# A change to a kernel

A Trainium2 kernel in raw Bass. Each change is traced through the code before it is run; then its result is given, and at the end why.

## The inputs

From the reference program:

~~~python
kernel_name = 'mk_prb_d1_jaxref_r4_55c6e7'
~~~

The reference program's inputs, by name, type and shape:

~~~text
L0_attn_hidden_states: float32 [4, 2048, 256]
L0_attn_Wq: float32 [256, 256]
L0_attn_Wk: float32 [256, 256]
L0_attn_Wv: float32 [256, 256]
L0_attn_conv_q: float32 [256, 4]
L0_attn_conv_k: float32 [256, 4]
L0_attn_conv_v: float32 [256, 4]
L0_attn_W_init: float32 [1, 16, 16, 16]
L0_attn_ln_gamma: float32 [16]
L0_attn_ln_beta: float32 [16]
L0_attn_Wg: float32 [256, 256]
L0_attn_Wo: float32 [256, 256]
L0_ffn_Wr: float32 [256, 16]
L0_ffn_br: float32 [16]
L0_ffn_W1: float32 [16, 256, 256]
L0_ffn_b1: float32 [16, 256]
L0_ffn_g1: float32 [16, 256]
L0_ffn_be1: float32 [16, 256]
L0_ffn_W2: float32 [16, 256, 256]
L0_ffn_b2: float32 [16, 256]
~~~

## The kernel

This version passes the check below. Parts that the changes do not touch are left out, as marked.

~~~python
from contextlib import ExitStack
import concourse.bass as bass
from concourse import mybir
F32 = mybir.dt.float32
F16 = mybir.dt.float16
I32 = mybir.dt.int32
ALU = mybir.AluOpType
ACT = mybir.ActivationFunctionType
X = mybir.AxisListType.X
P = 128
B, L, D = 4, 2048, 256
H, DK = 16, 16
NCH = L // P
W = B * P
NT = B * NCH
E, HID = 16, 256
SCALE_W = 64.0
UNSCALE = 1.0 / SCALE_W
EPS = 1e-5
EPS_NORM = 1e-12
SLOT_TILES = 144
GRP = 4
ZROWS = SLOT_TILES // NCH
MAGIC = 1597463007.0
PLACES = 16
ATT = 20
STEPS = 20
LINKS_F = 16
class Signal:
    def __init__(self, sem, per):
        self.sem, self.per = sem, per
    def at(self, i, k):
        return i * self.per + k
    def wait(self, eng, i, k):
        eng.wait_ge(self.sem, i * self.per + k)
    def wait_before(self, eng, i, back, k):
        if isinstance(i, int):
            if i - back < 0:
                return
        eng.wait_ge(self.sem, (i - back) * self.per + k if isinstance(i, int) else i * self.per + (k - back * self.per))
class Landed:
    def __init__(self, sems):
        self.sems = sems
    def sem(self, i):
        return self.sems[i % len(self.sems)]
    def wait(self, eng, i):
        eng.wait_ge(self.sem(i), 16 * (i // len(self.sems) + 1))
    def wait_before(self, eng, i, back):
        if i >= back:
            self.wait(eng, i - back)
    def wait_all(self, eng, count):
        for n, s in enumerate(self.sems):
# ... lines 53 to 57 left out
class Chain:
    def __init__(self, eng, sem, step, passed=None):
        self.eng, self.sem, self.step, self.i, self.n, self.passed = eng, sem, step, 0, 0, passed
# ... lines 61 to 65 left out
    def wait(self, next_apart=False):
        self.eng.wait_ge(self.sem, self.i * self.step + self.n)
        if next_apart:
            apart(self.eng, self.passed)
    def link(self, ins):
        self.count(ins)
# ... lines 72 to 85 stand in the diff
    xsort = nc.dram_tensor("xsort", (SLOT_TILES * P, 2 * D), F16, kind="Internal").ap()
    ctx = ExitStack()
    with ctx:
        def sb(name, shape, dt=F32, c=ctx):
            return c.enter_context(nc.sbuf_tensor(name, shape, dt))
        def sem(name, c=ctx):
            return c.enter_context(nc.semaphore(name))
        ident = sb("ident", [P, P])
# ... lines 94 to 96 left out
        attention(nc, a, sb, sem, ident, logits, xsort, xrows)
        mid = ExitStack()
        with mid:
# ... lines 100 to 106 left out
            experts(nc, a, sb, sem, ident, xsort, *kept)
        combine(nc, a, sb, sem, wts, slots)
def attention(nc, a, sb_, sem_, ident, logits, xsort, xrows):
    ctx = ExitStack()
    with ctx:
        def sb(name, shape, dt=F32):
            return sb_(name, shape, dt, ctx)
        def sem(name):
            return sem_(name, ctx)
        def sig(name, per):
            return Signal(sem(name), per)
        wh = sb("wh", [P, 4, 2, D], F16)
        wl = sb("wl", [P, 4, 2, D], F16)
        wo = sb("wo", [P, 2, D])
        rh = sb("rh", [P, 2, E], F16)
        rl = sb("rl", [P, 2, E], F16)
        taps = sb("taps", [P, 6, 4])
        gam = sb("gam", [P, 1])
        bet = sb("bet", [P, 1])
        br = sb("br", [P, E])
# ... lines 127 to 134 stand in the diff
        blank = sb("blank", [P, 2 * D], F16)
        raw = sb("raw", [P, B * 2, 32])
        sm = [sb(f"sm{n}", [P, B * 2, 32]) for n in range(2)]
        xs = [sb(f"xs{n}", [P, B, D]) for n in range(2)]
        stats = sb("stats", [P, B, 6])
        mv = sb("mv", [P, B, 2])
        var = sb("var", [P, B])
# ... lines 142 to 145 left out
        xT = [sb(f"xT{n}", [P, 4, W], F16) for n in range(3)]
        pre = sb("pre", [P, 6, B, P + 3])
        acc = [sb(f"acc{n}", [P, 2, W]) for n in range(2)]
        qt = [sb(f"qt{n}", [P, 2, W]) for n in range(2)]
        kt = sb("kt", [P, 2, W])
# ... lines 151 to 157 stand in the diff
        epsq = [sb(f"epsq{n}", [P, B * H]) for n in range(3)]
        ta = sb("ta", [P, B * H])
        tt = sb("tt", [P, B * H])
        ga = sb("ga", [P, B * H], I32)
        rk = sb("rk", [P, B * H])
        gate = [sb(f"gate{n}", [P, 2, W]) for n in range(3)]
        sc = [sb(f"sc{n}", [P, 4, 3, 64]) for n in range(2)]
        oc = [sb(f"oc{n}", [P, 2, W]) for n in range(2)]
        osq = sb("osq", [P, 2, W])
        tb = sb("tb", [P, B * H])
# ... lines 168 to 175 stand in the diff
        banks = [ctx.enter_context(nc.psum_tensor(f"bank{n}", [P, W], F32)) for n in range(3)]
# ... lines 177 to 183 stand in the diff
            @block.sync
            def _(sp):
                for dst, src in ((ident[:], a["ident"]), (taps[:], a["taps"]), (gam[:], a["gam"]), (bet[:], a["bet"]), (br[:], a["br"]),
                                 (causal[:], a["cmask"][:, 0:64]), (bdmask[:], a["bdmask"]), (parity[:], a["parity"]), (wo[:], a["wat"][4])):
                    sp.dma_start(dst, src).then_inc(loaded, 16)
                for r in range(4):
                    rows = slice(32 * r, 32 * r + 32)
                    sp.dma_start(raw[rows, :, :].rearrange("p (b h) c -> p b h c", h=2), a["winit"][rows, :, :, rows]).then_inc(loaded, 16)
# ... lines 192 to 196 left out
                sp.wait_ge(loaded, 13 * 16)
            @block.scalar
            def _(act):
                for m in range(4):
                    act.wait_ge(loaded_w[m % 2], 16 * (m // 2 + 1))
                    act.activation(wh[:, m, :, :].rearrange("p h n -> p (h n)"), wf[m % 2][:, 0, :], ACT.Copy,
                                   scale=SCALE_W).then_inc(split_h, 1)
                act.wait_ge(loaded_r, 16)
                act.activation(rh[:].rearrange("p h n -> p (h n)"), wr32[:, 0, 0:2 * E], ACT.Copy, scale=SCALE_W).then_inc(split_h, 1)
# ... lines 206 to 212 stand in the diff
                    v.scalar_tensor_tensor(out=wl[:, m, :, :].rearrange("p h n -> p (h n)"), in0=wf[m % 2][:, 0, :],
                                           scalar=SCALE_W, in1=wh[:, m, :, :].rearrange("p h n -> p (h n)"),
                                           op0=ALU.mult, op1=ALU.subtract).then_inc(split_l, 1)
                dve.wait_ge(split_h, 5)
                dve.wait_ge(loaded_r, 16)
                v.scalar_tensor_tensor(out=rl[:].rearrange("p h n -> p (h n)"), in0=wr32[:, 0, 0:2 * E], scalar=SCALE_W,
                                       in1=rh[:].rearrange("p h n -> p (h n)"), op0=ALU.mult, op1=ALU.subtract).then_inc(split_l, 1)
# ... lines 220 to 235 stand in the diff
            def _(pool):
# ... lines 237 to 243 stand in the diff
        xt_in = landed("xt_in", 3)
        s_var, s_root, s_nb, s_xn, s_xh, s_xl = (sig("var_ok", 1), sig("root_ok", 1), sig("nb_ok", 1), sig("xn_ok", 4),
                                                 sig("xh_ok", 1), sig("xl_ok", 1))
        s_lg, s_lge = sig("logit_mm", 1), sig("logit_ok", 1)
        s_proj, s_p, s_tap, s_g = sig("proj_mm", 8), sig("pre_ok", 6), sig("tap_ok", 6), sig("gate_ok", 2)
        s_conv, s_hist, s_silu = sig("conv_ok", 6), sig("hist_ok", 1), sig("silu_ok", 3)
        s_qsq, s_ksq, s_km, s_sum, s_epsq, s_ta, s_rk = (sig("qsq_ok", 1), sig("ksq_ok", 1), sig("km_ok", 4), sig("sum_mm", 1),
                                                        sig("epsq_ok", 1), sig("ta_ok", 1), sig("rk_chain", 11))
        s_kT, s_kn, s_vT, s_vp, s_vbd = sig("kT_mm", 2), sig("kn_ok", 2), sig("vT_mm", 2), sig("vp_ok", 2), sig("vbd_ok", 4)
# ... lines 253 to 258 stand in the diff
            out = []
            for s in range(STEPS):
                for p in range(PLACES):
                    for place, name, rate in pieces:
                        if rate == 1 and place % PLACES == p:
                            i = s - place // PLACES
                        elif rate == 2 and place % (PLACES // 2) == p % (PLACES // 2):
                            i = (s * PLACES + p - place) // (PLACES // 2)
                        else:
                            continue
                        if 0 <= i < NCH:
# ... lines 270 to 286 stand in the diff
        def wait_bank(eng, name, i):
            n = turn[name, i]
            if n >= 3:
                before, j = users[n - 3]
                signal, k = freed[before]
                signal.wait(eng, j, k)
                if before[0] == "p":
                    s_p.wait(eng, j, k)
        xt_order = sequence([(9, "route", 2), (A - 6, "att", 1)])
        xt_turn = {at: n for n, at in enumerate(xt_order)}
# ... lines 297 to 300 left out
        block = ctx.enter_context(nc.Block())
        @block.sync
        def _(sp):
            def load(j):
# ... lines 305 to 310 left out
            def load_columns(use):
                def f(i):
                    n = xt_turn[use, i]
                    xr_out.wait(sp, i)
                    if n >= 3:
                        used, j = xt_order[n - 3]
                        (s_lg if used == "route" else s_proj).wait(sp, j, 1 if used == "route" else 8)
                    sp.dma_start_transpose(xT[n % 3][:], xrows[i]).then_inc(xt_in.sem(n), 16)
                return f
            def store_at(i):
                s_at.wait(sp, i, 2)
                sp.dma_start(a["attn_rows"][:, i * P:(i + 1) * P, :].rearrange("b t c -> t b c"), at[:]).then_inc(at_out.sem(i), 16)
            def blank_slots(i):
# ... lines 324 to 330 stand in the diff
        @block.vector
        def _(dve):
            v = nc.vector
            c_n, c_conv, c_k, c_o = Chain(dve, chain_n, 8), Chain(dve, chain_conv, 12), Chain(dve, s_rk.sem, 11), Chain(dve, s_ro.sem, 11)
            def moments(j):
# ... lines 336 to 346 left out
                v.tensor_scalar(var[:], mv[:, :, 1], EPS, None, ALU.add).then_inc(s_var.sem, 1)
# ... lines 348 to 357 left out
            def conv(pair):
                def f(i):
                    c_conv.start(i, 4 * pair)
                    c = acc[pair % 2]
                    for j in range(3):
                        if j:
                            c_conv.wait()
                        for o in range(2):
# ... lines 366 to 370 left out
                            ins = v.scalar_tensor_tensor(out=y, in0=pre[:, blk, :, j:j + P], scalar=taps[:, blk, j:j + 1],
                                                         in1=y, op0=ALU.mult, op1=ALU.add)
# ... lines 373 to 378 left out
                        s_conv.wait(dve, i, 6)
                        v.tensor_copy(pre[:, :, :, 0:3].rearrange("p k b t -> p (k b) t"),
                                      pre[:, :, :, P:P + 3].rearrange("p k b t -> p (k b) t")).then_inc(s_hist.sem, 1)
# ... lines 382 to 397 stand in the diff
                inverse_sqrt(nc, c_k, rk[:], ta[:], tt[:], ga[:])
                c_k.end()
            def values(i):
                for n in range(2):
# ... lines 402 to 405 left out
                    v.tensor_tensor(vp[:, 2 * n:2 * n + 2, :].rearrange("p b (h k) -> p (b h) k", k=DK),
                                    bank(f"vT{n}", i)[:].rearrange("p (h k) -> p h k", k=DK),
                                    rk[:, 2 * n * H:(2 * n + 2) * H][:, :, None].to_broadcast([P, 2 * H, DK]),
                                    ALU.mult).then_inc(s_vp.sem, 1)
            def mask_scores(t):
                def f(i):
                    s_s.wait(dve, i, t + 1)
                    s_cross.wait(dve, i, t + 1)
                    if t < 2:
                        s_o.wait_before(dve, i, 1, 7 + t)
                    else:
                        s_o.wait(dve, i, t - 1)
                    v.tensor_tensor(sc[t % 2][:, :, 0:3:2, :], sbank[:, :, 0:192].rearrange("p r (k s) -> p r k s", s=64)[:, :, 0:3:2, :],
                                    causal[:, None, None, :].to_broadcast([P, 4, 2, 64]), ALU.mult).then_inc(s_sc.sem, 1)
                return f
            def accumulate(i):
                s_u.wait(dve, i, 1)
# ... lines 423 to 434 stand in the diff
                    s_R.wait(dve, i, o + 1)
                    s_wo.wait_before(dve, i, 1, 2)
                    v.scalar_tensor_tensor(out=og[:, o, :], in0=oc[i % 2][:, o, :], scalar=gam[:], in1=bank(f"R{o}", i)[:],
                                           op0=ALU.mult, op1=ALU.mult).then_inc(s_t.sem, 1)
                for o in range(2):
                    s_t.wait(dve, i, o + 1)
                    v.scalar_tensor_tensor(out=og[:, o, :], in0=og[:, o, :], scalar=bet[:], in1=gate[i % 3][:, o, :],
                                           op0=ALU.add, op1=ALU.mult).then_inc(s_og.sem, 1)
            work = {"moments": moments, "bias": bias, "logit": logit, "km": key_masks, "rk": key_norm, "v": values,
                    "raw": accumulate, "ro": out_norm, "og": scale}
            work.update({f"c{n}": conv(n) for n in range(3)})
# ... lines 446 to 453 stand in the diff
            def high(j):
                s_xn.wait(act, j, 4)
                xr_out.wait_before(act, j, 2)
                act.activation(xhl[j % 2][:, :, 0, :], xn[:], ACT.Copy).then_inc(s_xh.sem, 1)
            def evac(blk):
                def f(i):
                    s_proj.wait(act, i, blk + 1)
                    s_hist.wait_before(act, i, 1, 1)
                    src = bank(f"p{blk}", i)[:].rearrange("p (b t) -> p b t", b=B)
                    act.activation(pre[:, blk, :, 3:], src, ACT.Copy, scale=UNSCALE).then_inc(s_p.sem, 1)
                    if blk < 2:
                        s_silu.wait_before(act, i, 1, 3)
                    elif blk >= 4:
                        s_silu.wait(act, i, 1)
                    act.activation(acc[blk // 2 % 2][:, blk % 2, :].rearrange("p (b t) -> p b t", b=B), src, ACT.Copy,
# ... lines 469 to 471 left out
                def f(i):
                    s_proj.wait(act, i, 7 + h)
                    s_og.wait_before(act, i, 3, 2)
                    act.activation(gate[i % 3][:, h, :], bank(f"g{h}", i)[:], ACT.Copy, scale=UNSCALE).then_inc(s_g.sem, 1)
                return f
            def silu(pair):
                def f(i):
                    s_conv.wait(act, i, 2 * pair + 2)
                    if pair == 0:
                        s_o.wait_before(act, i, 2, 8)
                    if pair == 1:
                        s_kT.wait_before(act, i, 1, 2)
                        s_km.wait_before(act, i, 1, 4)
                    if pair == 2:
                        s_vT.wait_before(act, i, 1, 2)
                    act.activation((qt[i % 2], kt, vt)[pair][:], acc[pair % 2][:], ACT.Silu).then_inc(s_silu.sem, 1)
                return f
            def query_squares(i):
# ... lines 490 to 492 left out
            def key_squares(i):
# ... lines 494 to 497 left out
                def f(i):
                    s_kT.wait(act, i, n + 1)
                    s_u.wait_before(act, i, 1, 1)
                    act.activation(kn[:, 2 * n:2 * n + 2, :].rearrange("p b c -> p (b c)"), bank(f"kT{n}", i)[:], ACT.Copy).then_inc(s_kn.sem, 1)
                return f
            def spread(i):
                s_vp.wait(act, i, 2)
                s_o.wait_before(act, i, 1, 8)
                for s in range(2):
                    for e in range(2):
                        src = vp[64 * s:64 * s + 64, :, :].rearrange("p b (k e v) -> p (b k) e v", e=2, v=DK)[:, :, e, :]
                        dst = vbd[64 * e:64 * e + 64, :, s, :, 16 * e:16 * e + 16]
                        act.activation(dst, src.rearrange("p (b k) v -> p b k v", b=B), ACT.Copy).then_inc(s_vbd.sem, 1)
            def cross(t):
                def f(i):
                    s_s.wait(act, i, t + 1)
                    if t < 2:
                        s_o.wait_before(act, i, 1, 7 + t)
                    else:
                        s_o.wait(act, i, t - 1)
                    act.activation(sc[t % 2][:, :, 1, :], sbank[:, :, 64:128], ACT.Copy).then_inc(s_cross.sem, 1)
                return f
            def out(b):
                def f(i):
                    s_o.wait(act, i, 2 * b + 2)
                    src = obank[:, 0:256].rearrange("p (h t) -> p h t", h=2)
                    if b == 0:
                        s_t.wait_before(act, i, 2, 2)
                        s_vm.wait_before(act, i, 1, 1)
# ... lines 527 to 553 stand in the diff
            def root(j):
                s_var.wait(pool, j, 1)
                s_xn.wait_before(pool, j, 2, 4)
                pool.tensor_tensor(rstd[j % 2][:], var[:], half[:], ALU.pow).then_inc(s_root.sem, 1)
            def normal(j):
# ... lines 559 to 562 left out
                for b in range(B):
                    pool.tensor_scalar(xn[:, b, :], xs[j % 2][:, b, :], rstd[j % 2][:, b:b + 1], nbias[j % 2][:, b:b + 1],
                                       ALU.mult, ALU.add).then_inc(s_xn.sem, 1)
# ... lines 566 to 570 left out
            def state(i):
                s_raw.wait(pool, i, 1)
                s_o.wait_before(pool, i, 1, 8)
                pool.tensor_tensor(sm[(i + 1) % 2][:], raw[:], pmask[:, None, :].to_broadcast([P, B * 2, 32]), ALU.mult).then_inc(s_sm.sem, 1)
            work = {"root": root, "normal": normal, "low": low, "state": state}
# ... lines 576 to 578 left out
        def _(pe):
            mm = nc.tensor.matmul
            def route(j):
# ... lines 582 to 584 left out
                for b in range(B):
                    cols = slice(b * P, (b + 1) * P)
                    n = 0
                    for part, w in ((0, rh), (0, rl), (2, rh)):
                        for h in range(2):
                            last = mm(out[:, b * E:(b + 1) * E], x[:, part + h, cols], w[:, h, :], start=n == 0, stop=n == 5)
                            n += 1
                last.then_inc(s_lg.sem, 1)
            def project(blk):
                name = f"p{blk}" if blk < 6 else f"g{blk - 6}"
                def f(i):
# ... lines 596 to 601 left out
                    for w, part in ((wh, 0), (wl, 0), (wh, 2)):
                        for h in range(2):
                            last = mm(bank(name, i)[:], w[:, m, h, o * P:(o + 1) * P], x[:, part + h, :], start=n == 0, stop=n == 5)
                            n += 1
                    last.then_inc(s_proj.sem, 1)
                return f
            def flip_keys(n):
                def f(i):
                    s_silu.wait(pe, i, 2)
                    wait_bank(pe, f"kT{n}", i)
                    for b in range(2):
                        for h in range(2):
                            last = nc.tensor.transpose(bank(f"kT{n}", i)[:, b * 256 + h * P:b * 256 + (h + 1) * P],
                                                       kt[:, h, (2 * n + b) * P:(2 * n + b + 1) * P], ident[:])
                    last.then_inc(s_kT.sem, 1)
                return f
            def sums(i):
                s_qsq.wait(pe, i, 1)
# ... lines 620 to 630 stand in the diff
                    wait_bank(pe, f"vT{n}", i)
                    for b in range(2):
                        for h in range(2):
                            last = mm(bank(f"vT{n}", i)[:, b * 256 + h * P:b * 256 + (h + 1) * P],
                                      vt[:, h, (2 * n + b) * P:(2 * n + b + 1) * P], centre[:], start=True, stop=True)
                    last.then_inc(s_vT.sem, 1)
                return f
            def scores(t):
                def f(i):
# ... lines 640 to 645 left out
                    else:
                        s_sc.wait(pe, i, t)
                        s_cross.wait(pe, i, t)
# ... lines 649 to 655 stand in the diff
            def outputs(t):
                def f(i):
                    b, h = divmod(t, 2)
# ... lines 659 to 669 left out
                    for r in range(4):
                        rows = slice(32 * r, 32 * r + 32)
                        mm(o[rows, h * P:(h + 1) * P], sm[i % 2][rows, 2 * b + h, :], qt[i % 2][rows, h, b * P:(b + 1) * P],
                           start=True, stop=False, skip_group_check=True)
                    s = sc[t % 2]
                    for r in range(4):
                        rows = slice(32 * r, 32 * r + 32)
                        mm(o[rows, h * P:(h + 1) * P], vbd[:, b, 0, 4 * h + r, :], s[:, r, 0:2, :].rearrange("p k s -> p (k s)"),
                           start=False, stop=False, skip_group_check=True)
                    for r in range(4):
                        rows = slice(32 * r, 32 * r + 32)
                        last = mm(o[rows, h * P + 64:(h + 1) * P], vbd[:, b, 1, 4 * h + r, :], s[:, r, 2, :],
                                  start=False, stop=True, skip_group_check=True)
                    last.then_inc(s_o.sem, 1)
                return f
            def update(i):
                s_kn.wait(pe, i, 2)
                s_vp.wait(pe, i, 2)
                wait_bank(pe, "u", i)
                for b in range(B):
                    for h in range(2):
                        for r in range(4):
                            cols = slice(h * P + 32 * r, h * P + 32 * r + 32)
                            last = mm(bank("u", i)[32 * r:32 * r + 32, (2 * b + h) * 32:(2 * b + h + 1) * 32], kn[:, b, cols], vp[:, b, cols],
                                      start=True, stop=True)
                last.then_inc(s_u.sem, 1)
# ... lines 696 to 718 stand in the diff
                    wait_bank(pe, f"wo{n}", i)
                    for b in range(2):
                        for h in range(2):
                            last = mm(bank(f"wo{n}", i)[:, b * 256:(b + 1) * 256], og[:, h, (2 * n + b) * P:(2 * n + b + 1) * P], wo[:, h, :],
# ... lines 723 to 732 stand in the diff
                work[name](i)
def routing(nc, a, sb_, sem_, xsort, xrows, logits, wts, slots, eid, w1h, w1l, w2h, w2l, brow, ones3):
    ctx = ExitStack()
    with ctx:
        def sb(name, shape, dt=F32):
            return sb_(name, shape, dt, ctx)
        def sem(name):
            return sem_(name, ctx)
        prob = sb("prob", [P, NT, E])
        work = sb("work", [P, NT, E])
        pick = [sb(f"pick{n}", [P, NT, E]) for n in range(2)]
        scan = [sb(f"scan{n}", [P, NT, E]) for n in range(2)]
        top = sb("top", [P, 2, NT])
        col = sb("col", [P, NT])
# ... lines 747 to 763 left out
        bank = ctx.enter_context(nc.psum_tensor("rank_bank", [P, 4, 512], F32))
# ... lines 765 to 771 left out
        NC = 2 * E // 2
        def chunk(m):
            src = a["w1"] if m < NC // 2 else a["w2"]
# ... lines 775 to 777 left out
        with nc.Block() as block:
            @block.sync
            def _(sp):
# ... lines 781 to 797 left out
            def _(act):
                act.wait_ge(r_max, 1)
                act.activation(work[:], work[:], ACT.Exp).then_inc(r_exp, 1)
                for m in range(NC):
                    act.wait_ge(w_in[m % 2], 16 * (m // 2 + 1))
                    act.activation(chunk(m)[1][0], stage[m % 2][:], ACT.Copy, scale=SCALE_W).then_inc(w_hi, 1)
            @block.vector
            def _(dve):
# ... lines 806 to 881 left out
            def _(pe):
                pe.wait_ge(r_mask, 1)
                for n, lhs in enumerate((tri, ones)):
                    for k in range(2):
                        last = nc.tensor.matmul(bank[:, 2 * n + k, :], lhs[:], both[:, 32 * k:32 * k + 32, :].rearrange("p t e -> p (t e)"),
                                                start=True, stop=True)
                last.then_inc(r_rank, 1)
# ... lines 889 to 901 left out
def experts(nc, a, sb_, sem_, ident, xsort, eid, w1h, w1l, w2h, w2l, brow, ones3):
    ctx = ExitStack()
    with ctx:
        def sb(name, shape, dt=F32):
            return sb_(name, shape, dt, ctx)
        def sem(name):
            return sem_(name, ctx)
# ... lines 909 to 922 left out
        g1 = sb("g1", [P, 2, E])
        be1 = sb("be1", [P, 2, E])
        def banks(name):
            return [ctx.enter_context(nc.psum_tensor(f"{name}{n}", [P, 512], F32)) for n in range(2)]
        hb, tb, yb = banks("hb"), banks("tb"), banks("yb")
        def sig(name, per):
            return Signal(sem(name), per)
# ... lines 930 to 969 left out
            def _(pool):
                def gelu_low(u, par):
                    f_glh.wait(pool, u, 1)
                    f_y.wait_before(pool, u, 2, 1)
                    pool.tensor_tensor(gll[par][:], gl[par][:], glh[par][:], ALU.subtract).then_inc(f_gll.sem, 1)
                run(pool, [(4, gelu_low)])
# ... lines 976 to 1054 left out
        def sb(name, shape, dt=F32):
            return sb_(name, shape, dt, ctx)
        def sem(name):
            return sem_(name, ctx)
# ... lines 1059 to 1067 left out
        def sig(name, per):
            return Signal(sem(name), per)
# ... lines 1070 to 1092 left out
            def _(act):
                def store(i, par):
                    c_two.wait(act, i, 4)
                    act.dma_start(rows("out", i), xr[par][:]).then_inc(c_out[par], 16)
                run(act, store)
# ... lines 1098 to 1134 left out
    rows = lambda w: w.reshape(2, P, -1).transpose(1, 0, 2)
# ... lines 1136 to 1173 left out
    for name, (shape, dtype) in SCRATCH.items():
# ... lines 1175 to 1178 left out
~~~

## The check

Each version is built for the chip and then run in the instruction-level simulator with its race detector on. The run must end, and the outputs must be finite and agree with the reference within bounds. A version can fail by a data race, a semaphore race, a deadlock, NaN or inf, wrong values, a read of memory that it has not written, or a refusal by the build. The simulator fills memory that was never written with NaN and refuses most reads of bytes that still belong to an earlier tile.

## Change 1, to the kernel above

~~~diff
--- before.py
+++ after.py
@@ -72,14 +72,17 @@
         self.wait()
     def end(self):
         assert self.n == self.step, f"{self.sem}: {self.n} links, not {self.step}"
-def inverse_sqrt(nc, chain, y, x, t, guess):
+def inverse_sqrt(nc, chain, y, x, t, guess, final=None, shape=None):
     chain.link(nc.vector.tensor_scalar(guess, x.bitcast(I32), 1, None, ALU.arith_shift_right))
     chain.link(nc.vector.tensor_scalar(guess, guess, -1.0, MAGIC, ALU.mult, ALU.add))
     src = guess.bitcast(F32)
-    for _ in range(3):
+    for n in range(3):
         chain.link(nc.vector.tensor_tensor(t, src, src, ALU.mult))
         chain.link(nc.vector.scalar_tensor_tensor(out=t, in0=t, scalar=-0.5, in1=x, op0=ALU.mult, op1=ALU.mult))
-        chain.link(nc.vector.scalar_tensor_tensor(out=y, in0=t, scalar=1.5, in1=src, op0=ALU.add, op1=ALU.mult))
+        if n == 2 and final is not None:
+            chain.link(nc.vector.scalar_tensor_tensor(out=final, in0=shape(t), scalar=1.5, in1=shape(src), op0=ALU.add, op1=ALU.mult))
+        else:
+            chain.link(nc.vector.scalar_tensor_tensor(out=y, in0=t, scalar=1.5, in1=src, op0=ALU.add, op1=ALU.mult))
         src = y
 def program(nc, a, debug=False):
     xrows = nc.dram_tensor("xrows_hl", (NCH, W, 2 * D), F16, kind="Internal").ap()
@@ -127,8 +130,9 @@
         causal = sb("causal", [P, 64])
         bdmask = sb("bdmask", [P, P])
         centre = sb("centre", [P, P])
-        heads = sb("heads", [P, 8])
-        heads16 = sb("heads16", [P, 8])
+        heads = sb("heads", [P, 2, 32])
+        heads16 = sb("heads16", [P, 32])
+        headsT = sb("headsT", [64, P])
         parity = sb("parity", [P, 2])
         pmask = sb("pmask", [P, 32])
         half = sb("half", [P, B])
@@ -151,7 +155,9 @@
         vt = sb("vt", [P, 2, W])
         qsq = sb("qsq", [P, 2, W])
         ksq = sb("ksq", [P, 2, W])
-        km = sb("km", [P, 2, 8, 2, 64])
+        km = [sb(f"km{n}", [P, 2, 8, 2, 64]) for n in range(2)]
+        sumT = sb("sumT", [P, W])
+        varT = sb("varT", [64, W])
         kn = sb("kn", [P, B, D])
         vp = sb("vp", [P, B, D])
         vbd = sb("vbd", [P, B, 2, 8, 32])
@@ -168,8 +174,8 @@
         ub = sb("ub", [P, B * H])
         gb = sb("gb", [P, B * H], I32)
         ro = sb("ro", [P, B * H])
-        rT = sb("rT", [B * H, P])
-        pick = sb("pick", [B * H, B * 2, P])
+        rop = sb("rop", [P, B, 2, 32])
+        rT = sb("rT", [64, W])
         og = sb("og", [P, 2, W])
         at = sb("at", [P, B, D])
         sbank = ctx.enter_context(nc.psum_tensor("sbank", [P, 4, W], F32))
@@ -177,7 +183,7 @@
         obank = ctx.enter_context(nc.psum_tensor("obank", [P, W], F32))
         loaded, loaded_r, split_h, split_l, ready = (sem(s) for s in ("loaded", "loaded_r", "split_h", "split_l", "ready"))
         loaded_w = [sem(f"loaded_w{n}") for n in range(2)]
-        w_chain = sem("w_chain")
+        w_chain, flipped = sem("w_chain"), sem("flipped")
         wf = [osq, og]
         wr32 = ksq
         with nc.Block() as block:
@@ -206,7 +212,7 @@
             @block.vector
             def _(dve):
                 v = nc.vector
-                c = Chain(dve, w_chain, 9)
+                c = Chain(dve, w_chain, 10)
                 for m in range(4):
                     dve.wait_ge(split_h, m + 1)
                     dve.wait_ge(loaded_w[m % 2], 16 * (m // 2 + 1))
@@ -220,16 +226,18 @@
                 dve.wait_ge(loaded, 13 * 16)
                 c.link(v.tensor_scalar(taps[:, :, 3], taps[:, :, 3], 1.0, UNSCALE, ALU.add, ALU.mult))
                 c.link(v.scalar_tensor_tensor(out=centre[:], in0=bdmask[:], scalar=-1.0 / DK, in1=ident[:], op0=ALU.mult, op1=ALU.add))
-                c.link(v.tensor_copy(heads[:], bdmask[:].rearrange("p (h k) -> p h k", k=DK)[:, :, 0]))
-                c.link(v.tensor_copy(pick[:].rearrange("p n (h k) -> p (n h) k", k=DK),
-                                     ident[0:B * H, 0:B * H][:, :, None].to_broadcast([B * H, B * H, DK])))
-                c.link(v.tensor_scalar(heads16[:], heads[:], 1.0 / DK, None, ALU.mult))
+                c.link(v.memset(heads[:], 0.0))
+                c.link(v.tensor_copy(heads[:, :, 0:8], bdmask[:].rearrange("p (h k) -> p h k", k=DK)[:, None, :, 0].to_broadcast([P, 2, 8])))
+                c.link(v.tensor_scalar(heads16[:], heads[:, 0, :], 1.0 / DK, None, ALU.mult))
+                c.link(v.memset(rop[:], 0.0))
                 c.link(v.tensor_copy(pmask[:].rearrange("p (e k) -> p e k", e=2), parity[:, :, None].to_broadcast([P, 2, DK])))
                 groups = raw[:].rearrange("p n (e k) -> p (n e) k", k=DK)
                 c.link(v.reduce_sum(tb[:, 0:16], groups, axis=X))
                 c.link(v.tensor_scalar(tb[:, 0:16], tb[:, 0:16], 1.0 / DK, None, ALU.mult))
                 c.link(v.tensor_tensor(groups, groups, tb[:, 0:16][:, :, None].to_broadcast([P, 16, DK]), ALU.subtract))
                 c.end()
+                dve.wait_ge(flipped, 1)
+                v.tensor_copy(headsT[:], banks[0][0:64, 0:P]).then_inc(ready, 1)
                 v.tensor_copy(sm[0][:], raw[:]).then_inc(ready, 1)
                 v.memset(pre[:], 0.0).then_inc(ready, 1)
             @block.gpsimd
@@ -237,7 +245,12 @@
                 pool.memset(vbd[:], 0.0).then_inc(ready, 1)
                 pool.memset(half[:], -0.5).then_inc(ready, 1)
                 pool.memset(blank[:], 0.0).then_inc(ready, 1)
-                pool.wait_ge(ready, 5)
+                pool.wait_ge(ready, 6)
+            @block.tensor
+            def _(pe):
+                pe.wait_ge(loaded, 13 * 16)
+                pe.wait_ge(w_chain, 10)
+                nc.tensor.transpose(banks[0][0:64, 0:P], heads[:].rearrange("p o h -> p (o h)"), ident[:]).then_inc(flipped, 1)
         def landed(name, n):
             return Landed([sem(f"{name}{k}") for k in range(n)])
         blanked, x_in, xr_out, at_out = landed("blanked", 1), landed("x_in", 2), landed("xr_out", 2), landed("at_out", 1)
@@ -253,6 +266,7 @@
         s_s, s_sc, s_cross, s_o, s_oe = (sig("score_mm", 8), sig("score_ok", 8), sig("cross_ok", 8), sig("o_mm", 8), sig("o_out", 8))
         s_u, s_raw, s_sm = sig("u_mm", 1), sig("raw_ok", 1), sig("sm_ok", 1)
         s_vm, s_ve, s_ro, s_R, s_t, s_og = (sig("var_mm", 1), sig("ve_ok", 1), sig("ro_chain", 11), sig("R_mm", 2), sig("t_ok", 2), sig("og_ok", 2))
+        s_sume, s_sumT, s_vare, s_varT = sig("sum_out", 1), sig("sum_T", 1), sig("var_out", 1), sig("var_T", 1)
         s_rT, s_rTe, s_wo, s_at = sig("rT_mm", 1), sig("rT_ok", 1), sig("wo_mm", 2), sig("at_ok", 2)
         chain_n, chain_conv = sem("chain_n"), sem("chain_conv")
         def sequence(pieces):
@@ -270,17 +284,17 @@
                             out.append((name, i))
             return out
         A = ATT
-        pe_order = sequence([(12, "route", 2)]
-                            + [(A + n, f"p{k}", 1) for k, n in enumerate((0, 2, 4, 6, 8, 10))]
-                            + [(A + 12, "g0", 1), (A + 13, "g1", 1), (A + 10, "kT0", 1), (A + 11, "kT1", 1), (A + 11, "sums", 1),
-                               (A + 14, "vT0", 1), (A + 14, "vT1", 1)]
+        pe_order = sequence([(A + 18 + 2 * t, f"o{t}", 1) for t in range(8)]
                             + [(A + 16 + 2 * t, f"s{t}", 1) for t in range(8)]
-                            + [(A + 18 + 2 * t, f"o{t}", 1) for t in range(8)]
-                            + [(A + 20, "u", 1), (A + 34, "var", 1), (A + 36, "rT", 1), (A + 37, "R0", 1), (A + 37, "R1", 1), (A + 39, "wo0", 1), (A + 39, "wo1", 1)])
-        freed = {"route": (s_lge, 1), "g0": (s_g, 1), "g1": (s_g, 2), "kT0": (s_kn, 1), "kT1": (s_kn, 2), "sums": (s_ta, 1),
-                 "vT0": (s_vp, 1), "vT1": (s_vp, 2), "u": (s_raw, 1), "var": (s_ve, 1), "rT": (s_rTe, 1), "R0": (s_t, 1), "R1": (s_t, 2), "wo0": (s_at, 1), "wo1": (s_at, 2)}
+                            + [(A + 2 * k + 1, f"p{k}", 1) for k in range(6)]
+                            + [(A + 13, "g0", 1), (A + 15, "g1", 1), (A + 11, "kT0", 1), (A + 12, "kT1", 1), (A + 12, "sums", 1), (A + 13, "sumT", 1),
+                               (A + 14, "vT0", 1), (A + 15, "vT1", 1), (12, "route", 2),
+                               (A + 20, "u", 1), (A + 34, "var", 1), (A + 35, "varT", 1), (A + 37, "rT", 1), (A + 38, "R", 1),
+                               (A + 40, "wo0", 1), (A + 41, "wo1", 1)])
+        freed = {"route": (s_lge, 1), "g0": (s_g, 1), "g1": (s_g, 2), "kT0": (s_kn, 1), "kT1": (s_kn, 2), "sums": (s_sume, 1), "sumT": (s_ta, 1),
+                 "vT0": (s_vp, 1), "vT1": (s_vp, 2), "u": (s_raw, 1), "var": (s_vare, 1), "varT": (s_ve, 1), "rT": (s_rTe, 1), "R0": (s_t, 1), "R1": (s_t, 2), "wo0": (s_at, 1), "wo1": (s_at, 2)}
         freed.update({f"p{k}": (s_tap, k + 1) for k in range(6)})
-        users = [at for at in pe_order if at[0] in freed]
+        users = [(n, i) for name, i in pe_order for n in (("R0", "R1") if name == "R" else (name,)) if n in freed]
         turn = {at: n for n, at in enumerate(users)}
         def bank(name, i):
             return banks[turn[name, i] % 3]
@@ -324,7 +338,7 @@
                 rows = xsort[i * ZROWS * P:(i + 1) * ZROWS * P, :]
                 sp.dma_start(rows.rearrange("(p j) c -> p j c", p=P), blank[:, None, :].to_broadcast([P, ZROWS, 2 * D])).then_inc(blanked.sem(i), 16)
             work = {"blank": blank_slots, "load": load, "rows": store_rows, "route": load_columns("route"), "att": load_columns("att"), "out": store_at}
-            for name, i in sequence([(0, "load", 2), (8, "rows", 2), (9, "route", 2), (A - 6, "att", 1), (A + 41, "out", 1), (A + 4, "blank", 1)]):
+            for name, i in sequence([(0, "load", 2), (8, "rows", 2), (9, "route", 2), (A - 6, "att", 1), (A + 42, "out", 1), (A + 4, "blank", 1)]):
                 work[name](i)
             for ring in (blanked, xr_out, at_out):
                 ring.wait_all(sp, NCH)
@@ -382,16 +396,19 @@
                 return f
             def key_masks(i):
                 s_silu.wait(dve, i, 2)
-                s_s.wait_before(dve, i, 1, 8)
+                s_s.wait_before(dve, i, 2, 8)
                 for o in range(2):
                     for e in range(2):
-                        v.tensor_scalar(km[:, o, :, e, :], kt[:, o, :].rearrange("p (k s) -> p k s", s=64),
+                        v.tensor_scalar(km[i % 2][:, o, :, e, :], kt[:, o, :].rearrange("p (k s) -> p k s", s=64),
                                         parity[:, e:e + 1], None, ALU.mult).then_inc(s_km.sem, 1)
             def key_norm(i):
-                s_sum.wait(dve, i, 1)
+                s_sumT.wait(dve, i, 1)
                 s_ve.wait_before(dve, i, 3, 1)
-                v.tensor_scalar(epsq[i % 3][:], bank("sums", i)[:, 0:64], EPS_NORM, EPS, ALU.add, ALU.mult).then_inc(s_epsq.sem, 1)
-                v.tensor_scalar(ta[:], bank("sums", i)[:, 64:128], EPS_NORM, None, ALU.add).then_inc(s_ta.sem, 1)
+                sums = bank("sumT", i)[:].rearrange("p (b g h) -> p b g h", b=B, g=4)
+                v.tensor_scalar(epsq[i % 3][:].rearrange("p (b o h) -> p b o h", b=B, o=2), sums[:, :, 0:2, 0:8], EPS_NORM, EPS,
+                                ALU.add, ALU.mult).then_inc(s_epsq.sem, 1)
+                v.tensor_scalar(ta[:].rearrange("p (b o h) -> p b o h", b=B, o=2), sums[:, :, 2:4, 0:8], EPS_NORM, None,
+                                ALU.add).then_inc(s_ta.sem, 1)
                 s_ta.wait(dve, i, 1)
                 s_vp.wait_before(dve, i, 1, 2)
                 c_k.start(i)
@@ -423,12 +440,13 @@
                 s_sm.wait_before(dve, i, 1, 1)
                 v.tensor_tensor(raw[:], raw[:], bank("u", i)[:, 0:256].rearrange("p (n c) -> p n c", c=32), ALU.add).then_inc(s_raw.sem, 1)
             def out_norm(i):
-                s_vm.wait(dve, i, 1)
-                v.tensor_tensor(tb[:], epsq[i % 3][:], bank("var", i)[:, 0:64], ALU.add).then_inc(s_ve.sem, 1)
+                s_varT.wait(dve, i, 1)
+                v.tensor_tensor(tb[:].rearrange("p (b o h) -> p b o h", b=B, o=2), epsq[i % 3][:].rearrange("p (b o h) -> p b o h", b=B, o=2),
+                                bank("varT", i)[:, 0:256].rearrange("p (b o h) -> p b o h", b=B, o=2)[:, :, :, 0:8], ALU.add).then_inc(s_ve.sem, 1)
                 s_ve.wait(dve, i, 1)
                 s_rT.wait_before(dve, i, 1, 1)
                 c_o.start(i)
-                inverse_sqrt(nc, c_o, ro[:], tb[:], ub[:], gb[:])
+                inverse_sqrt(nc, c_o, ro[:], tb[:], ub[:], gb[:], rop[:, :, :, 0:8], lambda t: t.rearrange("p (b o h) -> p b o h", b=B, o=2))
                 c_o.end()
             def scale(i):
                 for o in range(2):
@@ -446,8 +464,8 @@
             work.update({f"m{t}": mask_scores(t) for t in range(8)})
             for name, i in sequence([(A + 17 + 2 * t, f"m{t}", 1) for t in range(8)]
                                     + [(3, "moments", 2), (5, "bias", 2), (13, "logit", 2)]
-                                    + [(A + 4, "c0", 1), (A + 8, "c1", 1), (A + 12, "c2", 1), (A + 15, "km", 1), (A + 13, "rk", 1), (A + 15, "v", 1),
-                                       (A + 21, "raw", 1), (A + 35, "ro", 1), (A + 38, "og", 1)]):
+                                    + [(A + 5, "c0", 1), (A + 9, "c1", 1), (A + 13, "c2", 1), (A + 14, "km", 1), (A + 14, "rk", 1), (A + 16, "v", 1),
+                                       (A + 21, "raw", 1), (A + 36, "ro", 1), (A + 39, "og", 1)]):
                 work[name](i)
         @block.scalar
         def _(act):
@@ -527,27 +545,35 @@
                     act.activation(oc[i % 2][:, :, b * P:(b + 1) * P], src, ACT.Copy).then_inc(s_oe.sem, 1)
                     act.activation(osq[:, :, b * P:(b + 1) * P], src, ACT.Square).then_inc(s_oe.sem, 1)
                 return f
+            def sum_rows(i):
+                s_sum.wait(act, i, 1)
+                s_sumT.wait_before(act, i, 1, 1)
+                act.activation(sumT[:], bank("sums", i)[:], ACT.Copy).then_inc(s_sume.sem, 1)
+            def var_rows(i):
+                s_vm.wait(act, i, 1)
+                s_varT.wait_before(act, i, 1, 1)
+                act.activation(varT[:], bank("var", i)[0:64, :], ACT.Copy).then_inc(s_vare.sem, 1)
             def root_rows(i):
                 s_rT.wait(act, i, 1)
                 s_R.wait_before(act, i, 1, 2)
-                act.activation(rT[:], bank("rT", i)[0:B * H, 0:P], ACT.Copy).then_inc(s_rTe.sem, 1)
+                act.activation(rT[:], bank("rT", i)[0:64, :], ACT.Copy).then_inc(s_rTe.sem, 1)
             def evac_out(i):
                 at_out.wait_before(act, i, 1)
                 for n in range(2):
                     s_wo.wait(act, i, n + 1)
                     act.activation(at[:, 2 * n:2 * n + 2, :].rearrange("p b c -> p (b c)"), bank(f"wo{n}", i)[:], ACT.Copy).then_inc(s_at.sem, 1)
-            work = {"high": high, "qsq": query_squares, "ksq": key_squares, "spread": spread, "rT": root_rows, "at": evac_out}
+            work = {"high": high, "qsq": query_squares, "ksq": key_squares, "spread": spread, "rT": root_rows, "sums": sum_rows, "var": var_rows, "at": evac_out}
             work.update({f"e{k}": evac(k) for k in range(6)})
             work.update({f"g{h}": evac_gate(h) for h in range(2)})
             work.update({f"silu{n}": silu(n) for n in range(3)})
             work.update({f"kn{n}": keys(n) for n in range(2)})
             work.update({f"x{t}": cross(t) for t in range(8)})
             work.update({f"out{b}": out(b) for b in range(B)})
-            for name, i in sequence([(A + 37, "rT", 1), (A + 40, "at", 1)] + [(A + 20 + 4 * b, f"out{b}", 1) for b in range(B)]
+            for name, i in sequence([(A + 34, "var", 1), (A + 37, "rT", 1), (A + 41, "at", 1)] + [(A + 20 + 4 * b, f"out{b}", 1) for b in range(B)]
                                     + [(A + 17 + 2 * t, f"x{t}", 1) for t in range(8)]
-                                    + [(A + 1 + 2 * k, f"e{k}", 1) for k in range(6)]
-                                    + [(7, "high", 2), (A + 13, "g0", 1), (A + 14, "g1", 1), (A + 5, "silu0", 1), (A + 9, "silu1", 1), (A + 13, "silu2", 1),
-                                       (A + 6, "qsq", 1), (A + 10, "ksq", 1), (A + 11, "kn0", 1), (A + 12, "kn1", 1), (A + 16, "spread", 1)]):
+                                    + [(A + 2 + 2 * k, f"e{k}", 1) for k in range(6)]
+                                    + [(7, "high", 2), (A + 14, "g0", 1), (A + 16, "g1", 1), (A + 6, "silu0", 1), (A + 10, "silu1", 1), (A + 14, "silu2", 1),
+                                       (A + 7, "qsq", 1), (A + 11, "ksq", 1), (A + 12, "kn0", 1), (A + 13, "kn1", 1), (A + 12, "sums", 1), (A + 17, "spread", 1)]):
                 work[name](i)
         @block.gpsimd
         def _(pool):
@@ -620,11 +646,16 @@
                 s_ksq.wait(pe, i, 1)
                 wait_bank(pe, "sums", i)
                 for n, sq in enumerate((qsq, ksq)):
-                    for b in range(B):
-                        for h in range(2):
-                            col = n * 64 + b * H + h * 8
-                            last = mm(bank("sums", i)[:, col:col + 8], sq[:, h, b * P:(b + 1) * P], heads[:], start=True, stop=True)
+                    for h in range(2):
+                        g = 2 * n + h
+                        last = mm(bank("sums", i)[32 * g:32 * g + 32, :], heads[:, 0, :], sq[:, h, :], start=True, stop=True)
                 last.then_inc(s_sum.sem, 1)
+            def flip_sums(i):
+                s_sume.wait(pe, i, 1)
+                wait_bank(pe, "sumT", i)
+                for b in range(B):
+                    last = nc.tensor.transpose(bank("sumT", i)[:, b * P:(b + 1) * P], sumT[:, b * P:(b + 1) * P], ident[:])
+                last.then_inc(s_sumT.sem, 1)
             def flip_values(n):
                 def f(i):
                     s_silu.wait(pe, i, 3)
@@ -649,7 +680,7 @@
                     for s, cols in enumerate((slice(0, P), slice(P, 192))):
                         for r in range(4):
                             rows = slice(32 * r, 32 * r + 32)
-                            last = mm(sbank[:, r, cols], km[rows, h, 2 * b + s, :, :].rearrange("p e s -> p (e s)"),
+                            last = mm(sbank[:, r, cols], km[i % 2][rows, h, 2 * b + s, :, :].rearrange("p e s -> p (e s)"),
                                       qt[i % 2][rows, h, b * P + 64 * s:(b + 1) * P], start=True, stop=True)
                     last.then_inc(s_s.sem, 1)
                 return f
@@ -696,23 +727,28 @@
             def variances(i):
                 s_oe.wait(pe, i, 8)
                 wait_bank(pe, "var", i)
+                for h in range(2):
+                    last = mm(bank("var", i)[32 * h:32 * h + 32, :], heads16[:], osq[:, h, :], start=True, stop=True)
+                last.then_inc(s_vm.sem, 1)
+            def flip_variances(i):
+                s_vare.wait(pe, i, 1)
+                wait_bank(pe, "varT", i)
                 for b in range(B):
-                    for h in range(2):
-                        last = mm(bank("var", i)[:, b * H + h * 8:b * H + h * 8 + 8], osq[:, h, b * P:(b + 1) * P], heads16[:],
-                                  start=True, stop=True)
-                last.then_inc(s_vm.sem, 1)
+                    last = nc.tensor.transpose(bank("varT", i)[:, b * 64:(b + 1) * 64], varT[:, b * P:(b + 1) * P], ident[0:64, 0:64])
+                last.then_inc(s_varT.sem, 1)
             def flip_roots(i):
                 s_ro.wait(pe, i, 11)
                 wait_bank(pe, "rT", i)
-                nc.tensor.transpose(bank("rT", i)[0:B * H, 0:P], ro[:], ident[:]).then_inc(s_rT.sem, 1)
-            def roots(h):
-                def f(i):
-                    s_rTe.wait(pe, i, 1)
+                for b in range(B):
+                    last = nc.tensor.transpose(bank("rT", i)[0:64, b * P:(b + 1) * P], rop[:, b, :, :].rearrange("p o h -> p (o h)"), ident[:])
+                last.then_inc(s_rT.sem, 1)
+            def roots(i):
+                s_rTe.wait(pe, i, 1)
+                for h in range(2):
                     wait_bank(pe, f"R{h}", i)
-                    for b in range(B):
-                        last = mm(bank(f"R{h}", i)[:, b * P:(b + 1) * P], pick[:, 2 * b + h, :], rT[:], start=True, stop=True)
-                    last.then_inc(s_R.sem, 1)
-                return f
+                for h in range(2):
+                    rows = slice(32 * h, 32 * h + 32)
+                    mm(bank(f"R{h}", i)[:], headsT[rows, :], rT[rows, :], start=True, stop=True).then_inc(s_R.sem, 1)
             def project_out(n):
                 def f(i):
                     s_og.wait(pe, i, 2)
@@ -723,10 +759,10 @@
                                       start=h == 0, stop=h == 1)
                     last.then_inc(s_wo.sem, 1)
                 return f
-            work = {"route": route, "sums": sums, "u": update, "var": variances, "rT": flip_roots}
+            work = {"route": route, "sums": sums, "u": update, "sumT": flip_sums, "var": variances, "varT": flip_variances, "rT": flip_roots, "R": roots}
             work.update({f"p{k}": project(k) for k in range(6)})
             for n in range(2):
-                work.update({f"g{n}": project(6 + n), f"kT{n}": flip_keys(n), f"vT{n}": flip_values(n), f"R{n}": roots(n), f"wo{n}": project_out(n)})
+                work.update({f"g{n}": project(6 + n), f"kT{n}": flip_keys(n), f"vT{n}": flip_values(n), f"wo{n}": project_out(n)})
             work.update({f"s{t}": scores(t) for t in range(8)})
             work.update({f"o{t}": outputs(t) for t in range(8)})
             for name, i in pe_order:
~~~

### Trace

1. The diff, in order.
- `inverse_sqrt`: the last link may write `final` through `shape`.
- Tiles: padded `heads`, `heads16`; new `headsT`, `sumT`, `varT`, `rop`; `km` doubled; `rT` widened; `pick` removed.
- Setup: semaphore `flipped`, `w_chain` 10, `ready` 6, a PE transpose into `banks[0]`.
- Signals `s_sume`, `s_sumT`, `s_vare`, `s_varT`.
- `pe_order`, `freed`, `users`: new places, `R` claims two turns.
- SP `out` moves to A+42.
- DVE: `key_masks`, `key_norm`, `out_norm`, new places.
- ACT: `sum_rows`, `var_rows`, full-width `root_rows`, new places, with `at` at A+41.
- PE: `sums`, `flip_sums`, `km[i % 2]`, `variances`, `flip_variances`, `flip_roots`, `roots`.

2. Do the setup counts agree? The chain links are taps, centre, memset heads, copy heads, heads16, memset rop, pmask, reduce_sum, tensor_scalar, tensor_tensor: 10. `ready` gets three from pool and three from DVE (`headsT`, `sm[0]`, `pre`): 6. PE waits for `w_chain` 10 before reading `heads`, and DVE waits for `flipped` before reading the bank. These counts close.

3. Is the new `inverse_sqrt` still 11 links? Two, then three times three: 11. On n=2, `src` is `ro`, written on n=1. `rop[:, :, :, 0:8]` gets the result, and the columns 8..31 hold the zeros of the memset. `s_rT.wait_before(dve, i, 1, 1)` protects `rop` from its old reader.

4. Is the layout of the sums right? Output rows `32 * g` are column quadrants 0 to 96, each with its own `start=True`; the Trainium skill's PSUM page says the zero region is the bank times the quadrants written. Row 32g+h', column b*128+t becomes, after the transpose, column b*128+32g+h'. The view `b g h` with h=32 selects g 0:2 for queries and 2:4 for keys, columns 0:8. The destination order b, o, h equals the old column b*16+h*8+h'. All 32 columns of `heads` are initialised, so the padded rows are zero.

5. Variances: rows 32h+h' over 64 partitions go to `varT`, then 128x64 blocks at b*64, read as (b o h) with h=32. `tb` reads one PSUM operand and one SBUF operand. The roots use `headsT[rows, :]` and `rT[rows, :]` on the same 32 rows and write two different banks, R0 and R1, so the row tiles do not share a bank.

6. Is a buffer reused too early? `km[i % 2]` waits `s_s` of i-2, `sumT` waits `s_sumT` of i-1, `varT` waits `s_varT` of i-1, `rT` waits `s_R` count 2 of i-1. Each last reader is covered. SBUF grows by about 11.3 KiB, and an estimate of the attention tiles stays near 180 KB against about 208 KiB. PSUM is 4+1+3 banks.

7. The schedule remains. `sequence` gives a rate 1 piece time 16i+place and a rate 2 piece time 8i+place, ties in list order. With A=20, the early ties can be run:
- time A+12: PE `sums`, then ACT `sums`, nothing flows back.
- time A+14: ACT `silu2` needs `c2` at A+13; PE `vT0` needs `silu2`. No return edge.
- R1 needs the turn three back, `p2`, freed by ACT `e2` at the same time; `e2` needs only PE work one earlier.

8. Now the tie at time 61, where `wo1` for i=0 (place 61) sits. PE at time 60 emits route 6 (8*6+12=60), listed before `wo0` 0 (place 60). At time 61 it emits `p4` of i=2 (32+29), then `wo1` 0. The `s` and `o` pieces have even places and are no users anyway. So `users` runs: route 6, wo0 0, p4 2, wo1 0. `wait_bank(pe, "wo1", 0)` therefore waits for `users[n - 3]` = route 6, `freed` by `(s_lge, 1)`, that is, `logit_ok` of 6.

9. When does DVE reach `logit` 6? Its time is 8*6+13=61. The DVE list starts with the masks: place A+17+2t is 45 for t=4, and 45+16=61, so `m4` of i=1 stands first at time 61, then `bias`, then `logit` 6. The body of `logit` is left out, but `logit_ok` is its completion signal. `mask_scores(4)` holds `s_cross.wait(dve, i, t + 1)`, a wait for the fifth `cross_ok` of i=1.

10. Who gives that increment? ACT `x4` of i=1, place 45, time 61. The ACT list is `[(A + 34, "var", 1), (A + 37, "rT", 1), (A + 41, "at", 1)]`, then outs, then `x`. `at` of i=0 has place 61, so at s=3, p=13 it is issued before `x4` of i=1. `evac_out(0)` waits `s_wo.wait(act, i, n + 1)`, with n=1 the second increment, which is `wo1` 0.

11. Closing the ring: ACT `at` 0 waits PE `wo1` 0; PE `wo1` 0 waits `logit` 6; DVE `logit` 6 stands behind `m4` 1; `m4` 1 waits ACT `x4` 1; `x4` 1 stands behind `at` 0. Can an earlier increment meet a link? `s_lge` has per 1 and the wait is 6*1+1=7, so `logit` 6 itself is needed. `s_cross` needs 1*8+5=13, the thirteenth increment, which is `x4` 1. `s_wo` needs 2. None is met early.

12. Was this ring in the old places? There `at` of i=0 was at A+40, time 60, and so already ahead of `x4` of i=1 at time 61; but `wo1` was at A+39, time 59, before route 6 at time 60, so `wo1` 0 did not wait for `logit` 6. Moving `wo1` to A+41 puts it behind route 6 and creates the wait for `logit` 6; `at` at A+41 stays ahead of `x4` by list order. In a middle trip, i=4, `wo1` stands behind route 14 likewise; for i=5 route 16 does not exist, and for the last i=15 there is no `x4` of i=16. The first trip already stops.

13. Weighing: layouts, counts and buffer guards close. The wait ring at time 61 rests on fixed queue orders and does not depend on timing, so three engines stop for ever, before any output is checked. The forecast is a hang.

Verdict before the run: it deadlocks (chance of passing: 4 in 100).

### Result

The version deadlocked.

~~~text
DeadlockException: Deadlock detected!
simulate(): machine quiescent with 22 timeline(s) still parked — deadlock:
  Core 0: PE waits for DVE, DVE waits for ACT, ACT waits for PE.
  The program has branches, so an instruction said to be still to come may never run.
  Core 0: PE is stuck at I-6002 (Matmult, kernel.py:758): logit_ok (Sem125) is 6 and must be >= 7. DVE I-776 (TensorScalarPtr, kernel.py:369) would add 1, but comes 4 instructions after I-770, where DVE is stuck; 9 more instructions would add to it.
  Core 0: DVE is stuck at I-770 (EventSemaphore, just before kernel.py:435): cross_ok (Sem147) is 12 and must be >= 13. ACT I-3267 (Activation, kernel.py:536) would add 1, but comes 2 instructions after I-3264, where ACT is stuck; 115 more instructions would add to it.
  Core 0: ACT is stuck at I-3264 (Activation, kernel.py:564): wo_mm (Sem165) is 1 and must be >= 2. PE I-6005 (Matmult, kernel.py:758) would add 1, but comes 3 instructions after I-6002, where PE is stuck; 30 more instructions would add to it.
  Core 0: SP is stuck at I-224 (D
~~~

## Trying a fix

Step 11 found this ring: `logit_ok` 6 of 7, `cross_ok` 12 of 13 and `wo_mm` 1 of 2 are its three links. Moving `at` on ACT from A+41 to A+42 puts `x4` ahead of `evac_out` and keeps every new PE place.

~~~diff
--- before.py
+++ after.py
@@ -570,5 +570,5 @@
             work.update({f"x{t}": cross(t) for t in range(8)})
             work.update({f"out{b}": out(b) for b in range(B)})
-            for name, i in sequence([(A + 34, "var", 1), (A + 37, "rT", 1), (A + 41, "at", 1)] + [(A + 20 + 4 * b, f"out{b}", 1) for b in range(B)]
+            for name, i in sequence([(A + 34, "var", 1), (A + 37, "rT", 1), (A + 42, "at", 1)] + [(A + 20 + 4 * b, f"out{b}", 1) for b in range(B)]
                                     + [(A + 17 + 2 * t, f"x{t}", 1) for t in range(8)]
                                     + [(A + 2 + 2 * k, f"e{k}", 1) for k in range(6)]
~~~

At time 61 ACT now issues `x4`, so `m4`, `logit` 6 and `wo1` 0 can follow, and `at` 0 comes at 62. The later takers of its banks, `p5` and `kT1`, stand at 63 and 64 on PE. SP `out` at A+42 is another queue and only waits for `s_at`. Counts and space stay. The remaining risks are a tie through left-out waits, or a race or wrong value that the hang hid; passing looks likelier than not. Chance of passing: 77 in 100.

The patched version passed the check.

The run confirms that `at` at A+42 removes the ring and that no second fault was hidden behind it for this check; the patched version was not run on a chip. It cures the fault by changing one queue order, with no wait added and nothing of the change's layouts undone. It gives up the chance of `evac_out` going ahead of ACT pieces at A+41, such as `x4` of the next trip. The printed code shows another place to mend: listing `at` after the `x` pieces in ACT's `sequence` call would also put `x4` ahead of it at time 61, with `at` still at A+41. That version was not run.

## Why change 1 failed

An engine's instruction stream is in order, so a blocked wait holds everything behind it, and a ring of such waits never clears; the message shows this in "comes 2 instructions after I-3264, where ACT is stuck". The Trainium skill's hang page names an unsatisfiable set of semaphore waits as a cause of kernel hangs.

Before the change, `at` 0 at A+40 already stood ahead of `x4` 1, but `wo1` at A+39 came before route 6, so `wo1` 0 did not wait for `logit` 6. A chip would hang too, since the ring depends on queue order and not on timing; that is not run.

The trace in hindsight. The forecast of a hang was right. Steps 8 to 11 decided it, and the turn order and the times recount as they say.

Step 7 is false in one clause: "`e2` needs only PE work one earlier". `evac` also holds `s_hist.wait_before(act, i, 1, 1)`, a wait on DVE work of the previous trip. No ring follows from it, as the passing run bears out.

Step 6's "near 180 KB" rests on tiles left out and is an estimate; its growth of 11.3 KiB recounts to 11,584 bytes. Step 9 rests on the left-out body of `logit`; the message confirms that DVE's later instruction adds to `logit_ok`. Step 13 names three engines; the message shows SP stuck as well, outside the ring it names.

The patched version passed, which agrees with step 13 that layouts, counts and buffer guards close, as far as this check reaches.

To carry over. When a change moves pieces in static per-engine orders and also hands out PSUM banks by turn, work out which earlier user each turn waits for, then follow that wait through every engine's queue, ties included, since list order decides them.
